# A change to a kernel

A Trainium2 kernel in raw Bass. Each change is traced through the code before it is run; then its result is given, and at the end why.

## The inputs

From the reference program:

~~~python
kernel_name = 'mk_gnn_resnorm_d2_gnn_r8_ef6e15'
~~~

The reference program's inputs, by name, type and shape:

~~~text
x: float32 [6250, 128]
src: int32 [206250]
dst: int32 [206250]
edge_type_8: int32 [206250]
edge_weight: float32 [206250]
L0_gnn_rel_emb: float32 [8, 128, 128]
L1_gnn_W_msg: float32 [128, 128]
L1_gnn_b_msg: float32 [128]
L1_gnn_W_att: float32 [256, 1]
L1_gnn_b_att: float32 [1]
L1_gnn_W_ih: float32 [384, 128]
L1_gnn_b_ih: float32 [384]
L1_gnn_W_hh: float32 [384, 128]
L1_gnn_b_hh: float32 [384]
L1_gnn_gamma: float32 [128]
L1_gnn_beta: float32 [128]
~~~

## The kernel

This version passes the check below. Parts that the changes do not touch are left out, as marked.

~~~python
import concourse.bass as bass
from concourse import mybir
# ... lines 3 to 9 stand in the diff
ACT = mybir.ActivationFunctionType
AX = mybir.AxisListType
P = 128
NODES = 6250
FEAT = 128
RELS = 8
EDGES = 206250
EPS = 1e-5
TILES = 13
GROUP = TILES * P
GROUPS = -(-EDGES // GROUP)
LAST_EDGES = EDGES - (GROUPS - 1) * GROUP
SLOTS = 4
ROUNDS = GROUPS // SLOTS
WINDOW = 58
WINDOWS = -(-NODES // WINDOW)
BLOCKS = -(-NODES // P)
LAST_ROWS = NODES - (BLOCKS - 1) * P
PADDED = BLOCKS * P
SUM_COLS = PADDED + WINDOW
CHUNK = 448
# ... lines 31 to 53 stand in the diff
    with ctx:
        def sb(name, shape, dt=F32):
            return ctx.enter_context(nc.sbuf_tensor(name, shape, dt))
        def sem(name):
# ... lines 58 to 64 stand in the diff
        ones = sb("ones", [P, P])
        window_iota_i = sb("window_iota_i", [P, WINDOW], I32)
# ... lines 67 to 84 left out
        sums_t = node_space[:, PADDED:]
        att_rows = sb("att_rows", [P, SUM_COLS])
# ... lines 87 to 113 stand in the diff
        out_slots = sb("out_slots", [P, 4, MSG_ROW])
        stats = sb("stats", [P, BLOCKS, 6])
# ... lines 116 to 121 left out
        miss = sb("miss", [P, TILES + 1])
# ... lines 123 to 129 stand in the diff
        raw_dst_big = att_rows[:, 2 * GROUP:3 * GROUP]
        raw_key = raw_dst_big
# ... lines 132 to 147 stand in the diff
        ident_made = sem("ident_made")
        consts_made = sem("consts_made")
        consts_cast = sem("consts_cast")
        prep_step = sem("prep_step")
        diag_ready = sem("diag_ready")
# ... lines 153 to 159 stand in the diff
        edges_turned = sem("edges_turned")
# ... lines 161 to 173 left out
        sums_clear = sem("sums_clear")
        gathers_begun = sem("gathers_begun")
        class GatherSems:
            def __init__(self, tag, slots):
                self.words_here = [sem(f"words_here_{tag}{s}") for s in range(slots)]
                self.rows_here = [sem(f"rows_here_{tag}{s}") for s in range(slots)]
                self.sigmoids_ready = sem(f"sigmoids_ready_{tag}")
                self.shifted = sem(f"shifted_{tag}")
# ... lines 182 to 206 stand in the diff
        sum_turned = sem("sum_turned")
# ... lines 208 to 216 left out
        msg_biased = sem("msg_biased")
        msg_stored = [sem(f"msg_stored{s}") for s in range(4)]
        att_mm = sem("att_mm")
        att_copied = sem("att_copied")
        att_end_clear = sem("att_end_clear")
# ... lines 222 to 236 left out
        y_stats = sem("y_stats")
# ... lines 238 to 247 stand in the diff
                    body(r * 4 + s, r, s)
            body(BLOCKS - 1, (BLOCKS - 1) // 4, 0)
        def msg_block(i):
            return row_space[:, columns(i, MSG_ALL)]
        def columns(i, width):
            return slice(i * width, (i + 1) * width) if isinstance(i, int) else bass.ds(i * width, width)
        def by_case(engine, windows_fit, every):
            case_value = engine.value_load(case_i[0:1, 0:1], min_val=0, max_val=1)
            with engine.If(case_value < 1):
# ... lines 257 to 267 stand in the diff
                         edge_table[:, columns(g, WORD_COLS)]).then_inc(here, 16)
        @block.sync
        def _(sp):
            sp.wait_ge(pads_set, 5)
# ... lines 272 to 285 left out
            sp.dma_start(edge_table, edge_words.rearrange("p g w t -> p (g w t)")).then_inc(words_stored, 16)
            over_blocks(sp, load_x)
            sp.wait_ge(words_stored, 16)
            def words_layer0():
# ... lines 290 to 297 stand in the diff
                    with sp.Fori(0, GROUPS) as g:
                        sp.wait_ge(sems.added, g * WINDOWS + 1)
                        load_words(sp, g, 0, sems.words_here[0])
                return run
            by_case(sp, words_layer0, words_all(0))
            def load_xa(i, r, s):
                sp.wait_ge(rows_added, i + 1)
# ... lines 305 to 329 stand in the diff
                sp.dma_start(out[bass.ds(i * P, rows), :], out_slots[0:rows, s, 0:FEAT])\
# ... lines 331 to 335 left out
        def _(pool):
# ... lines 337 to 346 left out
            pool.affine_select(out=ident[:, :], in_=ident[:, :], compare_op=ALU.not_equal, fill=1.0,
                               base=0, pattern=[[-1, P]], channel_multiplier=1).then_inc(ident_made, 1)
# ... lines 349 to 367 stand in the diff
                pool.sem_inc(gathers_begun, 1)
                for t in range(TILES):
                    pool.indirect_dma_start(
                        out=gathered[:, s, t, 0:width], out_offset=None, in_=table,
# ... lines 372 to 388 stand in the diff
                    with pool.Fori(0, GROUPS) as g:
                        pool.wait_ge(sems.words_here[0], (g + 1) * 16)
                        gather_group(table, width, ROWS_WORD + layer, 0, sems.rows_here[0])
                return run
            for s in range(4):
                pool.wait_ge(rel_stored[s], 16 * ((BLOCKS - 1) // 4 + (2 if s == 0 else 1)))
            pool.wait_ge(base_ready, 1)
# ... lines 396 to 411 stand in the diff
                act.sem_inc(msg_stored[s], 16)
                act.sem_inc(out_stored[s], 16)
# ... lines 414 to 434 left out
            def evacuate(i, r, s):
# ... lines 436 to 441 left out
                rows = LAST_ROWS if isinstance(i, int) and i == BLOCKS - 1 else P
                act.dma_start(rel_table[bass.ds(i * P, rows), :], table_slots[0:rows, s, :])\
                   .then_inc(rel_stored[s], 16)
# ... lines 445 to 460 stand in the diff
            by_case(act, counts_layer0, nothing)
# ... lines 462 to 481 left out
            with act.Fori(0, CHUNKS) as j:
                act.wait_ge(att_mm, j + 1)
                nc.scalar.activation(att_rows[:, bass.ds(j * CHUNK, CHUNK)], psum[:, 4, 0:CHUNK], ACT.Copy)\
# ... lines 485 to 520 stand in the diff
                    with act.Fori(0, WINDOWS) as w:
                        act.wait_ge(sems.rows_here[0], (g + 1) * (16 * TILES))
                        act.wait_ge(sems.added, g * WINDOWS + w + 1)
                        for t in range(TILES):
                            last = nc.scalar.activation(
# ... lines 526 to 555 left out
        def _(pe):
            pe.sem_inc(rel_mm, 2)
            pe.sem_inc(x_turned, 4)
            pe.sem_inc(sum_turned, 2)
# ... lines 560 to 570 stand in the diff
            for n in range(2):
                last = nc.tensor.matmul(psum[:, 7, n * GROUPS:(n + 1) * GROUPS], ones[0:GROUPS, :],
# ... lines 573 to 617 left out
            def sum_group(s, half, bank, sems):
                for t in range(TILES):
                    last = nc.tensor.matmul(psum[:, bank, 0:WINDOW], gathered[:, s, t, 0:FEAT],
# ... lines 621 to 627 stand in the diff
                        pe.wait_ge(sems.rows_here[s], (r + 1) * (16 * TILES))
# ... lines 629 to 693 stand in the diff
                    with pe.Fori(0, GROUPS) as g:
                        with pe.Fori(0, WINDOWS) as w:
                            pe.wait_ge(sems.rows_here[0], (g + 1) * (16 * TILES))
# ... lines 697 to 712 left out
            def multiply_x1(i, r, s):
                pe.wait_ge(x1_slot, i + 1)
                pe.wait_ge(msg_biased, i + 3)
# ... lines 716 to 732 stand in the diff
                nc.tensor.matmul(psum[:, 4, 0:CHUNK], att_dst_rep[:, :], nodes_t[:, bass.ds(j * CHUNK, CHUNK)],
# ... lines 734 to 758 left out
        def _(dve):
# ... lines 760 to 762 left out
            dve.sem_inc(rows_added, 4)
            dve.sem_inc(msg_biased, 4)
            dve.sem_inc(att_copied, 1)
# ... lines 766 to 775 stand in the diff
            v.memset(raw_dst_big.bitcast(I32)[96:P, tail], 1 << 20).then_inc(pads_set, 1)
            v.memset(raw_dst.bitcast(I32)[96:P, tail], int(NO_MATCH)).then_inc(pads_set, 1)
            v.memset(raw_src[96:P, tail], 0.0).then_inc(pads_set, 1)
            v.memset(raw_type[96:P, tail], 0.0).then_inc(pads_set, 1)
            v.memset(raw_weight[96:P, tail], 0.0).then_inc(pads_set, 1)
            dve.wait_ge(consts_made, 4)
            v.tensor_copy(window_iota[:, :], window_iota_i[:, :]).then_inc(consts_cast, 1)
            v.tensor_copy(window_start[:, :], window_start_i[:, :]).then_inc(consts_cast, 1)
            g = slice(0, GROUPS)
            steps = [0]
            def step(*instructions):
                for instruction in instructions:
# ... lines 788 to 816 left out
            step(v.scalar_tensor_tensor(raw_type[g, :], raw_src[g, :], float(RELS), raw_type.bitcast(I32)[g, :],
                                        ALU.mult, ALU.add))
            dve.wait_ge(base_spread, 1)
# ... lines 820 to 829 stand in the diff
            v.tensor_sub(tiles(raw_key), tiles(raw_key),
# ... lines 831 to 837 stand in the diff
            v.tensor_add(gate_bias[:, :], b_ih_c[:, 0:2], b_hh_c[:, 0:2])
            v.tensor_scalar(att_dst_rep[:, :], ones[:, :], att_dst[:, 0:1], None, ALU.mult)\
# ... lines 840 to 860 left out
            def select_tile(layer, t, s, half, places):
                if layer == 0:
                    return v.tensor_scalar(select[:, half, t, :], window_iota[:, :], places[:, t:t + 1],
# ... lines 864 to 876 stand in the diff
                        dve.wait_ge(sems.words_here[s], (r + 1) * 16)
                        dve.wait_ge(sems.summed, g + 1)
# ... lines 879 to 926 stand in the diff
                    with dve.Fori(0, GROUPS) as g:
                        with dve.Fori(0, WINDOWS) as w:
                            dve.wait_ge(sems.words_here[0], (g + 1) * 16)
                            done = g * WINDOWS + w
# ... lines 931 to 937 left out
                            for t in range(TILES):
                                last = select_tile(layer, t, 0, 0, in_window)
                            last.then_inc(sems.select_ready, 1)
                            dve.wait_ge(sems.summed, done + 1)
                            to = sums_t[:, bass.ds(w * WINDOW, WINDOW)]
                            v.tensor_add(to, to, psum[:, 0, 0:WINDOW]).then_inc(sems.added, 1)
                return run
            dve.wait_ge(key_iota_made, 1)
            v.tensor_copy(key_iota, key_iota_i).then_inc(consts_cast, 1)
            dve.wait_ge(consts_cast, 3)
            dve.wait_ge(sums_clear, 1)
            by_case(dve, layer0, sweep_all(0))
# ... lines 950 to 982 left out
            def bias_messages(i, r, s):
                dve.wait_ge(msg_mm, i + 3)
                v.tensor_add(msg_block(i), psum[:, 2 + s % 2, 0:MSG_ALL], table_bias[:, :])\
# ... lines 986 to 1014 stand in the diff
            def update(j, half, valid):
                cols = bass.ds(j * CHUNK, CHUNK)
                slot = gru[:, half, :, :]
# ... lines 1018 to 1083 left out
~~~

## The check

Each version is built for the chip and then run in the instruction-level simulator with its race detector on. The run must end, and the outputs must be finite and agree with the reference within bounds. A version can fail by a data race, a semaphore race, a deadlock, NaN or inf, wrong values, a read of memory that it has not written, or a refusal by the build. The simulator fills memory that was never written with NaN and refuses most reads of bytes that still belong to an earlier tile. The race detector takes semaphore waits and drains, with what follows from them, as order. Queue order serves between TensorE's matmuls and transposes, except in the row-tile case below; on another engine it does not order a compute instruction's write after an earlier compute instruction's read, whatever the distance. It also counts as data races, when nothing orders them, two engines on one PSUM bank and 32-partition quadrant, reads included; two matmuls from different row tiles of one tiling mode into one bank and quadrant; and two Pool instructions in which different Q7 cores both read or both write the same 16 partitions, the cores being counted from each operand's start partition. A wait on an engine's compute instruction covers its earlier compute instructions. Most reads of SBUF or PSUM bytes last written under another tensor's name are refused, padding included.

## Change 1, to the kernel above

~~~diff
--- before.py
+++ after.py
@@ -3,7 +3,6 @@
 from contextlib import ExitStack
 F32 = mybir.dt.float32
 I32 = mybir.dt.int32
-BF16 = mybir.dt.bfloat16
 F16 = mybir.dt.float16
 U32 = mybir.dt.uint32
 ALU = mybir.AluOpType
@@ -31,23 +30,25 @@
 CHUNKS = PADDED // CHUNK
 MSG_ROW = FEAT + 1
 MSG_ALL = FEAT + 2
-DENSE = 3
-HI_CHUNK = 8
-HI_CHUNKS = -(-BLOCKS // HI_CHUNK)
-BANK_COLS = HI_CHUNK * WINDOW
-STEPS = DENSE * HI_CHUNKS
+PANEL = 8
+PANELS = -(-GROUPS // PANEL)
+LAST_PANEL = GROUPS - (PANELS - 1) * PANEL
+CHUNK_BLOCKS = 7
+COUNT_CHUNKS = BLOCKS // CHUNK_BLOCKS
+BANK_BLOCKS = 8
+BANKS = -(-BLOCKS // BANK_BLOCKS)
+BANK_COLS = BANK_BLOCKS * WINDOW
+PANEL_COLS = PANEL * WINDOW
 TILE_WINDOW = 16
 KEYS = BLOCKS * TILE_WINDOW
 TILE_START = [min(max(round(P * NODES / EDGES * t) - 5, 0), WINDOW - TILE_WINDOW) for t in range(TILES)]
-SPLITS = 3
-P_ROW = 32
-PQ = P_ROW + SPLITS * HI_CHUNK
-HOT_SLOTS = 3
+HOT_SLOTS = 4
 WORDS = 6
 ROWS_WORD = 4
 COUNT_COLS = BLOCKS * WINDOW
 NO_MATCH = -1.0
-assert TILE_START[-1] + TILE_WINDOW == WINDOW and ROUNDS % 2 == 1 and ROUNDS * SLOTS == GROUPS and (BLOCKS - 1) % 4 == 0 and CHUNKS * CHUNK == PADDED
+assert TILE_START[-1] + TILE_WINDOW == WINDOW and PANELS % 2 == 0 and COUNT_CHUNKS * CHUNK_BLOCKS == BLOCKS
+assert ROUNDS * SLOTS == GROUPS and (BLOCKS - 1) % 4 == 0 and CHUNKS * CHUNK == PADDED
 def build(nc, x, src, dst, edge_type, edge_weight, rel_emb, w_msg, b_msg, w_att, b_att, w_ih, b_ih,
           w_hh, b_hh, gamma, beta, out):
     ctx = ExitStack()
@@ -58,7 +59,7 @@
             return ctx.enter_context(nc.semaphore(name))
         rel_table = nc.dram_tensor("rel_table", (NODES, RELS * FEAT), F32, kind="Internal").ap()
         rel_table_rows = rel_table.rearrange("n (r f) -> (n r) f", r=RELS)
-        count_table = nc.dram_tensor("count_table", (ROUNDS * DENSE, P, COUNT_COLS), F16, kind="Internal").ap()
+        count_table = nc.dram_tensor("count_table", (GROUPS, P, COUNT_COLS), F16, kind="Internal").ap()
         edge_table = nc.dram_tensor("edge_table", (P, GROUPS * WORDS * TILES), I32, kind="Internal").ap()
         msg_table = nc.dram_tensor("msg_table", (NODES, MSG_ROW), F32, kind="Internal").ap()
         ident = sb("ident", [P, P])
@@ -87,27 +88,25 @@
         row_space = sb("row_space", [P, BLOCKS * MSG_ALL])
         node_rows = row_space[:, 0:PADDED]
         msg_rows = row_space[:, :].rearrange("p (b m) -> p b m", b=BLOCKS)
-        gathered = sb("gathered", [P, SLOTS, TILES, MSG_ROW])
+        stage_space = sb("stage_space", [P, COUNT_CHUNKS * CHUNK_BLOCKS * PANEL_COLS // 2])
+        gather_space = stage_space[:, 0:SLOTS * TILES * MSG_ROW]
+        gathered = gather_space.rearrange("p (s t m) -> p s t m", s=SLOTS, t=TILES)
+        counts_out_slots = stage_space[:, SLOTS * TILES * MSG_ROW:SLOTS * TILES * MSG_ROW + COUNT_COLS]\
+            .bitcast(F16).rearrange("p (s n) -> p s n", s=2)
+        counts = stage_space[:, :].bitcast(F16).rearrange("p (c g n) -> p c g n", c=COUNT_CHUNKS, g=PANEL)
         words = sb("words", [P, SLOTS, WORDS, TILES], I32)
         words_f = words[:, :, :, :].bitcast(F32)
         edge_words = node_space[:, 0:GROUPS * WORDS * TILES].bitcast(I32)\
             .rearrange("p (g w t) -> p g w t", g=GROUPS, w=WORDS)
-        counts = sb("counts", [P, DENSE, COUNT_COLS], F16)
-        factors = sb("factors", [P, HI_CHUNKS, BANK_COLS])
+        factors = sb("factors", [P, CHUNK_BLOCKS, PANEL_COLS])
         hot_space = factors[:, :, :].rearrange("p c n -> p (c n)").bitcast(F16)
         key_hot = hot_space[:, 0:HOT_SLOTS * KEYS].rearrange("p (s n) -> p s n", s=HOT_SLOTS)
         lo_hot = hot_space[:, HOT_SLOTS * KEYS:HOT_SLOTS * (KEYS + P)].rearrange("p (s n) -> p s n", s=HOT_SLOTS)
         key_iota = hot_space[:, HOT_SLOTS * (KEYS + P):HOT_SLOTS * (KEYS + P) + KEYS]
-        parts = sb("parts", [P, SPLITS, 2, HI_CHUNKS * HI_CHUNK], BF16)
-        rests = sb("rests", [P, 2, 2, BLOCKS])
-        pq_cols = sb("pq_cols", [P, HI_CHUNKS, PQ], BF16)
-        pq_t = sb("pq_t", [PQ, HI_CHUNKS, P], BF16)
-        q_parts = sb("q_parts", [SPLITS, SUM_COLS], BF16)
-        pq_moving = sb("pq_moving", [PQ, DENSE, BANK_COLS], BF16)
+        q_panel = sb("q_panel", [P, 2, PANEL_COLS])
         tile_starts = sb("tile_starts", [P, TILES])
         in_window = sb("in_window", [P, TILES])
         select = sb("select", [P, 2, TILES, WINDOW])
-        ident_bf16 = sb("ident_bf16", [P, P], BF16)
         x_slots = sb("x_slots", [P, 4, FEAT])
         block_slots = sb("block_slots", [P, 2, P])
         block_slots2 = sb("block_slots2", [P, 2, P])
@@ -123,7 +122,7 @@
         diag = sb("diag", [P, 2, GROUPS])
         case = sb("case", [P, 2])
         group_base = sb("group_base", [P, 1])
-        base_row = sb("base_row", [P, GROUPS + 2 + SLOTS], I32)
+        base_row = sb("base_row", [P, PANEL + GROUPS], I32)
         case_i = sb("case_i", [P, 1], I32)
         raw_src = att_rows[:, 0:GROUP]
         raw_type = att_rows[:, GROUP:2 * GROUP]
@@ -132,16 +131,15 @@
         raw_dst = row_space[:, 0:GROUP]
         raw_weight = row_space[:, GROUP:2 * GROUP]
         raw_lo = row_space[:, 2 * GROUP:3 * GROUP]
-        gather_space = gathered[:, :, :, :].rearrange("p s t m -> p (s t m)")
         w_rows = gather_space[:, 4 * RELS * FEAT:4 * RELS * FEAT + 6 * FEAT].rearrange("p (w g f) -> p w g f", w=2, g=3)
         w_ih_rows = w_rows[:, 0, :, :]
         w_hh_rows = w_rows[:, 1, :, :]
         gru = gather_space[:, 0:12 * CHUNK].rearrange("p (s n c) -> p s n c", s=2, n=6)
-        key_iota_i = counts[:, 0, 0:2 * KEYS].bitcast(I32)
+        key_iota_i = gather_space[:, 5 * RELS * FEAT:5 * RELS * FEAT + KEYS].bitcast(I32)
+        assert 5 * RELS * FEAT + KEYS <= SLOTS * TILES * MSG_ROW
         table_slots = gather_space[:, 0:4 * RELS * FEAT]\
             .rearrange("p (s m) -> p s m", s=4)
         psum = ctx.enter_context(nc.psum_tensor("psum", [P, 8, 512], F32))
-        psum_bf16 = psum[:, :, :].bitcast(BF16)
         pads_set = sem("pads_set")
         raw_here = sem("raw_here")
         weights_here = sem("weights_here")
@@ -153,7 +151,7 @@
         base_spread = sem("base_spread")
         base_ready = sem("base_ready")
         starts_made = sem("starts_made")
-        moving_made = sem("moving_made")
+        base_clear = sem("base_clear")
         key_iota_made = sem("key_iota_made")
         bias_clear = sem("bias_clear")
         planes_ready = sem("planes_ready")
@@ -182,25 +180,18 @@
                 self.select_ready = sem(f"select_ready_{tag}")
                 self.summed = sem(f"summed_{tag}")
                 self.added = sem(f"added_{tag}")
-        one_window = [GatherSems(f"one{layer}_", slots) for layer, slots in ((0, SLOTS), (1, 2))]
+        one_window = GatherSems("one", SLOTS)
         all_windows = [GatherSems(f"all{layer}_", 1) for layer in range(2)]
         hot_ready = sem("hot_ready")
         hot_used = sem("hot_used")
         counts_out = sem("counts_out")
-        counts_stored = [sem(f"counts_stored{s}") for s in range(DENSE)]
-        parts_step = sem("parts_step")
-        pq_cols_ready = sem("pq_cols_ready")
-        q_turned = sem("q_turned")
-        q_copied = sem("q_copied")
-        pq_turned = sem("pq_turned")
-        pq_copied = sem("pq_copied")
-        counts_here = [sem(f"counts_here{s}") for s in range(DENSE)]
-        moving_ready = sem("moving_ready")
-        att_summed = sem("att_summed")
-        att_squashed = sem("att_squashed")
+        counts_stored = [sem(f"counts_stored{s}") for s in range(2)]
+        counts_here = [sem(f"counts_here{c}") for c in range(COUNT_CHUNKS)]
+        q_ready = sem("q_ready")
+        sigmoids_ready = sem("sigmoids_ready")
         factors_ready = sem("factors_ready")
         factors_used = sem("factors_used")
-        dense_summed = sem("dense_summed")
+        panel_added = sem("panel_added")
         sweep_done = [sem(f"sweep_done{layer}") for layer in range(2)]
         xa_here = [sem(f"xa_here{s}") for s in range(4)]
         sum_block = sem("sum_block")
@@ -238,10 +229,8 @@
         out_ready = sem("out_ready")
         out_stored = [sem(f"out_stored{s}") for s in range(4)]
         block = ctx.enter_context(nc.Block())
-        def chunk_width(c):
-            return min(HI_CHUNK, BLOCKS - c * HI_CHUNK) * WINDOW
-        def chunk_cols(c):
-            return slice(c * HI_CHUNK * WINDOW, c * HI_CHUNK * WINDOW + chunk_width(c))
+        def bank_width(c):
+            return min(BANK_BLOCKS, BLOCKS - c * BANK_BLOCKS) * WINDOW
         def over_blocks(engine, body):
             with engine.Fori(0, (BLOCKS - 1) // 4) as r:
                 for s in range(4):
@@ -257,11 +246,12 @@
                 windows_fit()
             with engine.Else():
                 every()
-        def over_rounds(engine, body):
-            with engine.Fori(0, ROUNDS // 2) as q:
+        def over_panels(engine, body):
+            with engine.Fori(0, PANELS // 2 - 1) as turn:
                 for parity in range(2):
-                    body(q * 2 + parity, q, parity)
-            body(ROUNDS - 1, ROUNDS // 2, 0)
+                    body(turn * 2 + parity, turn, parity, PANEL)
+            body(PANELS - 2, PANELS // 2 - 1, 0, PANEL)
+            body(PANELS - 1, PANELS // 2 - 1, 1, LAST_PANEL)
         WORD_COLS = WORDS * TILES
         def load_words(sp, g, s, here):
             sp.dma_start(words[:, s, :, :].rearrange("p w t -> p (w t)"),
@@ -290,8 +280,8 @@
                 with sp.Fori(0, ROUNDS) as r:
                     for s in range(SLOTS):
                         g = r * SLOTS + s
-                        sp.wait_ge(one_window[0].added, g + 1)
-                        load_words(sp, g, s, one_window[0].words_here[s])
+                        sp.wait_ge(one_window.added, g + 1)
+                        load_words(sp, g, s, one_window.words_here[s])
             def words_all(layer):
                 sems = all_windows[layer]
                 def run():
@@ -305,25 +295,26 @@
                 rows = LAST_ROWS if isinstance(i, int) and i == BLOCKS - 1 else P
                 sp.dma_start(x_slots[0:rows, s, :], x[bass.ds(i * P, rows), :]).then_inc(xa_here[s], 16)
             over_blocks(sp, load_xa)
-            def store_messages(i, r, s):
-                sp.wait_ge(msg_biased, i + 5)
-                rows = LAST_ROWS if isinstance(i, int) and i == BLOCKS - 1 else P
-                sp.dma_start(msg_table[bass.ds(i * P, rows), :], msg_block(i)[0:rows, 0:MSG_ROW])\
-                  .then_inc(msg_stored[s], 16)
-            over_blocks(sp, store_messages)
-            def loads_layer1():
-                for s in range(DENSE):
-                    sp.wait_ge(counts_stored[s], 16 * (ROUNDS + 1))
-                def loads(r, q, parity):
-                    sems = one_window[1]
-                    sp.wait_ge(sems.summed, r + 1)
-                    load_words(sp, r * SLOTS + DENSE, parity, sems.words_here[parity])
-                    for s in range(DENSE):
-                        sp.wait_ge(factors_ready, r * STEPS + HI_CHUNKS * (s + 1))
-                        counts_from = count_table[bass.ds(r * DENSE + s, 1), :, :].rearrange("a p n -> (a p) n")
-                        sp.dma_start(counts[:, s, :], counts_from).then_inc(counts_here[s], 16)
-                over_rounds(sp, loads)
-            by_case(sp, loads_layer1, words_all(1))
+            def counts_layer1():
+                for s in range(2):
+                    sp.wait_ge(counts_stored[s], 16 * (2 * ROUNDS + 1))
+                def load_counts(k, turn, parity, groups):
+                    for c in range(COUNT_CHUNKS):
+                        sp.wait_ge(factors_ready, k * BLOCKS + (c + 1) * CHUNK_BLOCKS)
+                        cols = slice(c * CHUNK_BLOCKS * WINDOW, (c + 1) * CHUNK_BLOCKS * WINDOW)
+                        counts_from = count_table[bass.ds(k * PANEL, groups), :, cols]
+                        sp.dma_start(counts[:, c, 0:groups, :], counts_from.rearrange("g p n -> p g n"))\
+                          .then_inc(counts_here[c], 16)
+                over_panels(sp, load_counts)
+            def tables_layer1():
+                sp.wait_ge(msg_biased, BLOCKS + 4)
+                def store_messages(i, r, s):
+                    rows = LAST_ROWS if isinstance(i, int) and i == BLOCKS - 1 else P
+                    sp.dma_start(msg_table[bass.ds(i * P, rows), :], msg_block(i)[0:rows, 0:MSG_ROW])\
+                      .then_inc(msg_stored[s], 16)
+                over_blocks(sp, store_messages)
+                words_all(1)()
+            by_case(sp, counts_layer1, tables_layer1)
             def store_out(i, r, s):
                 sp.wait_ge(out_ready, i + 1)
                 rows = LAST_ROWS if isinstance(i, int) and i == BLOCKS - 1 else P
@@ -349,19 +340,7 @@
             for t in range(TILES):
                 last = pool.memset(tile_starts[:, t:t + 1], float(TILE_START[t]))
             last.then_inc(starts_made, 1)
-            pool.memset(pq_moving[:, :, :], 0.0).then_inc(moving_made, 1)
-            for part in range(SPLITS):
-                pool.wait_ge(moving_made, part + 1)
-                pool.affine_select(out=pq_moving[:, :, :], in_=pq_moving[:, :, :], compare_op=ALU.not_equal,
-                                   fill=1.0, base=-(P_ROW + part * HI_CHUNK),
-                                   pattern=[[0, DENSE], [-1, HI_CHUNK], [0, WINDOW]],
-                                   channel_multiplier=1).then_inc(moving_made, 1)
-            pool.memset(pq_cols[:, :, :], 0.0).then_inc(moving_made, 1)
-            pool.wait_ge(moving_made, SPLITS + 2)
-            pool.memset(pq_cols[:, :, 0:SPLITS], 1.0).then_inc(moving_made, 1)
-            pool.memset(parts[:, :, :, :], 0.0).then_inc(moving_made, 1)
-            pool.memset(q_parts[:, PADDED:SUM_COLS], 0.0).then_inc(moving_made, 1)
-            pool.memset(base_row[:, :], 0).then_inc(moving_made, 1)
+            pool.memset(base_row[:, :], 0).then_inc(base_clear, 1)
             pool.wait_ge(words_stored, 16)
             pool.memset(sums_t[:, :], 0.0).then_inc(sums_clear, 1)
             def gather_group(table, width, plane, s, rows_here):
@@ -372,17 +351,11 @@
                         in_offset=bass.IndirectOffsetOnAxis(ap=words[:, s, plane, t:t + 1].bitcast(U32),
                                                             axis=0)).then_inc(rows_here, 16)
             def gather_layer0():
-                sems = one_window[0]
+                sems = one_window
                 with pool.Fori(0, ROUNDS) as r:
                     for s in range(SLOTS):
                         pool.wait_ge(sems.words_here[s], (r + 1) * 16)
                         gather_group(rel_table_rows, FEAT, ROWS_WORD, s, sems.rows_here[s])
-            def gather_layer1():
-                sems = one_window[1]
-                def gather(r, q, parity):
-                    pool.wait_ge(sems.words_here[parity], (q + 1) * 16)
-                    gather_group(msg_table, MSG_ROW, ROWS_WORD + 1, parity, sems.rows_here[parity])
-                over_rounds(pool, gather)
             def gather_all(layer, table, width):
                 sems = all_windows[layer]
                 def run():
@@ -396,16 +369,30 @@
             by_case(pool, gather_layer0, gather_all(0, rel_table_rows, FEAT))
             pool.wait_ge(rows_added, BLOCKS + 4)
             pool.memset(sums_t[:, :], 0.0).then_inc(sums_clear, 1)
-            for s in range(4):
-                pool.wait_ge(msg_stored[s], 16 * ((BLOCKS - 1) // 4 + (2 if s == 0 else 1)))
-            by_case(pool, gather_layer1, gather_all(1, msg_table, MSG_ROW))
+            def q_windows():
+                def fill(k, turn, parity, groups):
+                    pool.wait_ge(sigmoids_ready, (k + 1) * BLOCKS)
+                    for i in range(groups):
+                        base = pool.value_load(base_row[0:1, bass.ds(k * PANEL + PANEL + i, 1)], min_val=0,
+                                               max_val=NODES - 1)
+                        last = pool.tensor_copy(q_panel[:, parity, i * WINDOW:(i + 1) * WINDOW],
+                                                att_rows[:, bass.ds(base, WINDOW)])
+                    last.then_inc(q_ready, 1)
+                pool.wait_ge(att_copied, CHUNKS + 1)
+                pool.wait_ge(att_end_clear, 1)
+                over_panels(pool, fill)
+            def gather_messages():
+                for s in range(4):
+                    pool.wait_ge(msg_stored[s], 16 * ((BLOCKS - 1) // 4 + (2 if s == 0 else 1)))
+                gather_all(1, msg_table, MSG_ROW)()
+            by_case(pool, q_windows, gather_messages)
         @block.scalar
         def _(act):
             act.sem_inc(rel_act, 2)
             act.sem_inc(x1_copied, 2)
             act.sem_inc(counts_out, 1)
-            act.sem_inc(att_squashed, 3)
-            for s in range(DENSE):
+            act.sem_inc(sigmoids_ready, 2 * BLOCKS)
+            for s in range(2):
                 act.sem_inc(counts_stored[s], 16)
             for s in range(4):
                 act.sem_inc(rel_stored[s], 16)
@@ -445,16 +432,18 @@
             over_blocks(act, evacuate)
             def counts_layer0():
                 with act.Fori(0, ROUNDS) as r:
-                    for s in range(DENSE):
-                        act.wait_ge(hot_used, r * (DENSE * TILES) + TILES * (s + 1) + HOT_SLOTS)
-                        act.wait_ge(counts_stored[s], (r + 1) * 16)
-                        for c in range(HI_CHUNKS):
+                    for s in range(SLOTS):
+                        g = r * SLOTS + s
+                        act.wait_ge(hot_used, g * TILES + TILES + HOT_SLOTS)
+                        act.wait_ge(counts_stored[s % 2], (r * 2 + s // 2 + 1) * 16)
+                        for c in range(BANKS):
                             last = nc.scalar.activation(
-                                counts[:, s, chunk_cols(c)], psum[:, 1 + c, 0:chunk_width(c)], ACT.Copy)
+                                counts_out_slots[:, s % 2, c * BANK_COLS:c * BANK_COLS + bank_width(c)],
+                                psum[:, 1 + c, 0:bank_width(c)], ACT.Copy)
                         last.then_inc(counts_out, 1)
-                        act.wait_ge(counts_out, r * DENSE + s + 2)
-                        counts_to = count_table[bass.ds(r * DENSE + s, 1), :, :].rearrange("a p n -> (a p) n")
-                        act.dma_start(counts_to, counts[:, s, :]).then_inc(counts_stored[s], 16)
+                        act.wait_ge(counts_out, g + 2)
+                        act.dma_start(count_table[bass.ds(g, 1), :, :].rearrange("a p n -> (a p) n"),
+                                      counts_out_slots[:, s % 2, :]).then_inc(counts_stored[s % 2], 16)
             def nothing():
                 act.nop()
             act.wait_ge(base_ready, 1)
@@ -485,36 +474,16 @@
                   .then_inc(att_copied, 1)
             act.wait_ge(att_copied, CHUNKS + 1)
             act.wait_ge(att_end_clear, 1)
-            def fill_moving(n, slot):
-                base = act.value_load(base_row[0:1, bass.ds(n, 1)], min_val=0, max_val=NODES - 1)
-                nc.scalar.activation(
-                    pq_moving[0:SPLITS, slot, :].rearrange("k (h w) -> k h w", h=HI_CHUNK),
-                    q_parts[:, bass.ds(base, WINDOW)].rearrange("k (h w) -> k h w", h=1)
-                    .broadcast_to((SPLITS, HI_CHUNK, WINDOW)), ACT.Copy).then_inc(moving_ready, 1)
             def sigmoids_layer1():
-                sems = one_window[1]
-                act.wait_ge(q_copied, HI_CHUNKS)
-                fill_moving(2, 0)
-                def squash(r, q, parity):
-                    base = act.value_load(base_row[0:1, bass.ds(r * SLOTS + DENSE + 2, 1)], min_val=0,
-                                          max_val=NODES - 1)
-                    for j in range(STEPS):
-                        s, c = divmod(j, HI_CHUNKS)
-                        if c == 2:
-                            fill_moving(r * SLOTS + (s + 3 if s < 2 else 6), (s + 1) % DENSE)
-                        act.wait_ge(att_summed, r * STEPS + j + 1)
-                        act.wait_ge(factors_used, r * STEPS + j + 1)
-                        nc.scalar.activation(factors[:, c, 0:chunk_width(c)],
-                                             psum[:, 4 + j % 3, 0:chunk_width(c)], ACT.Sigmoid)\
-                          .then_inc(att_squashed, 1)
-                        if j < TILES:
-                            if j == 0:
-                                act.wait_ge(sems.rows_here[parity], (q + 1) * (16 * TILES))
-                                act.wait_ge(sems.summed, r + 2)
-                            nc.scalar.activation(select[:, 0, j, :], att_rows[:, bass.ds(base, WINDOW)],
-                                                 ACT.Sigmoid, bias=gathered[:, parity, j, FEAT:MSG_ROW])\
-                              .then_inc(sems.sigmoids_ready, 1)
-                over_rounds(act, squash)
+                act.wait_ge(msg_biased, BLOCKS + 4)
+                def squash(k, turn, parity, groups):
+                    act.wait_ge(q_ready, k + 1)
+                    for b in range(BLOCKS):
+                        act.wait_ge(factors_used, k * BLOCKS + b + 1)
+                        nc.scalar.activation(factors[:, b % CHUNK_BLOCKS, 0:groups * WINDOW],
+                                             q_panel[:, parity, 0:groups * WINDOW], ACT.Sigmoid,
+                                             bias=msg_rows[:, b, FEAT:MSG_ROW]).then_inc(sigmoids_ready, 1)
+                over_panels(act, squash)
             def sigmoids_all():
                 sems = all_windows[1]
                 with act.Fori(0, GROUPS) as g:
@@ -560,11 +529,9 @@
             pe.sem_inc(x1_turned, 2)
             pe.sem_inc(msg_mm, 2)
             pe.sem_inc(y_turned, 2)
-            for layer in range(2):
-                pe.sem_inc(one_window[layer].summed, 2)
+            pe.sem_inc(one_window.summed, 2)
             pe.sem_inc(hot_used, HOT_SLOTS)
-            pe.sem_inc(factors_used, HI_CHUNKS)
-            pe.sem_inc(dense_summed, 1)
+            pe.sem_inc(factors_used, CHUNK_BLOCKS)
             pe.wait_ge(ident_made, 2)
             pe.wait_ge(consts_made, 4)
             pe.wait_ge(diag_ready, 2)
@@ -621,7 +588,7 @@
                                             select[:, half, t, :], start=(t == 0), stop=(t == TILES - 1))
                 last.then_inc(sems.summed, 1)
             def products_layer0():
-                sems = one_window[0]
+                sems = one_window
                 with pe.Fori(0, ROUNDS) as r:
                     for s in range(SLOTS):
                         g = r * SLOTS + s
@@ -629,65 +596,30 @@
                         pe.wait_ge(sems.added, g + SLOTS)
                         pe.wait_ge(sems.select_ready, g + 3)
                         sum_group(s, s % 2, 0, sems)
-                        if s < DENSE:
-                            pe.wait_ge(counts_out, r * DENSE + s + 1)
-                            for t in range(TILES):
-                                n = s * TILES + t
-                                pe.wait_ge(hot_ready, r * (DENSE * TILES) + n + 1)
-                                count_tile(t, n % HOT_SLOTS)
+                        pe.wait_ge(counts_out, g + 1)
+                        for t in range(TILES):
+                            pe.wait_ge(hot_ready, g * TILES + t + 1)
+                            count_tile(t, (s * TILES + t) % HOT_SLOTS)
             def count_tile(t, slot):
-                for c in range(HI_CHUNKS):
-                    blocks = min(HI_CHUNK, BLOCKS - c * HI_CHUNK)
-                    to = psum[:, 1 + c, 0:BANK_COLS].rearrange("p (h w) -> p h w", h=HI_CHUNK)
-                    keys = slice(c * HI_CHUNK * TILE_WINDOW, (c * HI_CHUNK + blocks) * TILE_WINDOW)
+                for c in range(BANKS):
+                    blocks = min(BANK_BLOCKS, BLOCKS - c * BANK_BLOCKS)
+                    to = psum[:, 1 + c, 0:BANK_COLS].rearrange("p (h w) -> p h w", h=BANK_BLOCKS)
+                    keys = slice(c * BANK_BLOCKS * TILE_WINDOW, (c * BANK_BLOCKS + blocks) * TILE_WINDOW)
                     last = nc.tensor.matmul(
                         to[:, 0:blocks, TILE_START[t]:TILE_START[t] + TILE_WINDOW], lo_hot[:, slot, :],
                         key_hot[:, slot, keys].rearrange("p (h w) -> p h w", h=blocks),
                         start=(t == 0), stop=(t == TILES - 1), skip_group_check=True)
                 last.then_inc(hot_used, 1)
-            def add_att(r, j):
-                s, c = divmod(j, HI_CHUNKS)
-                if c == 0:
-                    pe.wait_ge(moving_ready, r * DENSE + s + 1)
-                pe.wait_ge(att_squashed, r * STEPS + j + 1)
-                nc.tensor.matmul(psum[:, 4 + j % 3, 0:chunk_width(c)], pq_t[:, c, :],
-                                 pq_moving[:, s, 0:chunk_width(c)], start=True, stop=True)\
-                  .then_inc(att_summed, 1)
-            def multiply_messages(r, j):
-                s, c = divmod(j, HI_CHUNKS)
-                if c == 0:
-                    pe.wait_ge(one_window[1].added, r * SLOTS + (2, 3, 5)[s])
-                pe.wait_ge(factors_ready, r * STEPS + j + 1 + STEPS)
-                blocks = min(HI_CHUNK, BLOCKS - c * HI_CHUNK)
-                for h in range(blocks):
-                    b = c * HI_CHUNK + h
-                    last = nc.tensor.matmul(psum[:, s, 0:WINDOW], msg_rows[:, b, 0:FEAT],
-                                            factors[:, c, h * WINDOW:(h + 1) * WINDOW],
-                                            start=(b == 0), stop=(b == BLOCKS - 1))
-                last.then_inc(factors_used, 1)
             def products_layer1():
-                sems = one_window[1]
-                pe.wait_ge(pq_copied, 1)
-                add_att(0, 0)
-                add_att(0, 1)
-                def steps(last_round):
-                    def body(r, q, parity):
-                        for j in range(STEPS):
-                            if j + 2 < STEPS:
-                                add_att(r, j + 2)
-                            elif not last_round:
-                                add_att(r + 1, j + 2 - STEPS)
-                            multiply_messages(r, j)
-                            if j == TILES:
-                                pe.wait_ge(sems.rows_here[parity], (q + 1) * (16 * TILES))
-                                pe.wait_ge(sems.select_ready, r + 1)
-                                pe.wait_ge(sems.added, r * SLOTS + 4)
-                                sum_group(parity, 0, 3, sems)
-                    return body
-                with pe.Fori(0, ROUNDS // 2) as q:
-                    for parity in range(2):
-                        steps(False)(q * 2 + parity, q, parity)
-                steps(True)(ROUNDS - 1, ROUNDS // 2, 0)
+                pe.wait_ge(msg_biased, BLOCKS + 4)
+                def multiply(k, turn, parity, groups):
+                    pe.wait_ge(panel_added, k * PANEL + 1)
+                    for b in range(BLOCKS):
+                        pe.wait_ge(factors_ready, (k + 1) * BLOCKS + b + 1)
+                        nc.tensor.matmul(psum[:, parity, 0:groups * WINDOW], msg_rows[:, b, 0:FEAT],
+                                         factors[:, b % CHUNK_BLOCKS, 0:groups * WINDOW],
+                                         start=(b == 0), stop=(b == BLOCKS - 1)).then_inc(factors_used, 1)
+                over_panels(pe, multiply)
             def sum_all(layer):
                 sems = all_windows[layer]
                 def run():
@@ -716,17 +648,6 @@
                 nc.tensor.matmul(psum[:, 2 + s % 2, 0:MSG_ALL], block_slots2[:, s % 2, :], table_w[:, :],
                                  start=True, stop=True).then_inc(msg_mm, 1)
             over_blocks(pe, multiply_x1)
-            pe.wait_ge(pq_cols_ready, 1)
-            for c in range(HI_CHUNKS):
-                pe.wait_ge(q_copied, c) if c >= 1 else None
-                for b in range(c * HI_CHUNK, min((c + 1) * HI_CHUNK, BLOCKS)):
-                    last = nc.tensor.transpose(psum_bf16[0:SPLITS, 5, (b % HI_CHUNK) * P:(b % HI_CHUNK + 1) * P],
-                                               parts[:, :, 1, b], ident_bf16[:, :])
-                last.then_inc(q_turned, 1)
-            for c in range(HI_CHUNKS):
-                last = nc.tensor.transpose(psum_bf16[0:PQ, 7, c * P:(c + 1) * P], pq_cols[:, c, :],
-                                           ident_bf16[:, :])
-            last.then_inc(pq_turned, 1)
             pe.wait_ge(rep_ready, 1)
             with pe.Fori(0, CHUNKS) as j:
                 pe.wait_ge(att_copied, j + 1)
@@ -766,10 +687,11 @@
             dve.sem_inc(h_ready, 2)
             dve.sem_inc(y_block, 2)
             dve.sem_inc(y_copied, 2)
-            dve.sem_inc(one_window[0].select_ready, 2)
-            dve.sem_inc(factors_ready, STEPS)
+            dve.sem_inc(one_window.select_ready, 2)
+            dve.sem_inc(one_window.added, SLOTS)
+            dve.sem_inc(factors_ready, BLOCKS)
+            dve.sem_inc(panel_added, 1)
             for layer in range(2):
-                dve.sem_inc(one_window[layer].added, SLOTS)
                 dve.sem_inc(all_windows[layer].added, 1)
             tail = slice(LAST_EDGES, GROUP)
             v.memset(table_bias[:, MSG_ROW:MSG_ALL], 0.0).then_inc(bias_clear, 1)
@@ -820,10 +742,10 @@
             step(v.tensor_reduce(case[:, 0:1], psum[:, 7, GROUPS:2 * GROUPS], AX.X, ALU.max))
             step(v.tensor_scalar(case[:, 1:2], case[:, 0:1], 0.0, None, ALU.is_le),
                  v.tensor_scalar(case[:, 0:1], case[:, 0:1], 0.0, None, ALU.is_gt))
-            dve.wait_ge(moving_made, SPLITS + 6)
+            dve.wait_ge(base_clear, 1)
             step(v.tensor_mul(group_base[g, :], group_lo, case[g, 1:2]),
                  v.tensor_copy(case_i[:, :], case[:, 0:1]),
-                 v.tensor_scalar(base_row[:, 2:2 + GROUPS], psum[:, 7, 0:GROUPS], case[:, 1:2], None, ALU.mult))
+                 v.tensor_scalar(base_row[:, PANEL:PANEL + GROUPS], psum[:, 7, 0:GROUPS], case[:, 1:2], None, ALU.mult))
             step(v.tensor_scalar(raw_dst[g, :], raw_dst[g, :], group_base[g, :], None, ALU.subtract))
             step(v.scalar_tensor_tensor(raw_key[g, :], raw_key.bitcast(I32)[g, :], float(TILE_WINDOW),
                                         raw_dst[g, :], ALU.mult, ALU.add))
@@ -831,7 +753,6 @@
                          starts.rearrange("g (t e) -> g t e", e=1).broadcast_to((GROUPS, TILES, P)))\
              .then_inc(planes_ready, 1)
             dve.drain().then_inc(base_ready, 1)
-            v.tensor_copy(ident_bf16[:, :], ident[:, :])
             dve.wait_ge(gates_turned, 1)
             v.tensor_copy(w_ih_t[:, :, :].rearrange("p g o -> p (g o)"), psum[:, 5, 0:3 * P])
             v.tensor_copy(w_hh_t[:, :, :].rearrange("p g o -> p (g o)"), psum[:, 6, 0:3 * P])
@@ -864,13 +785,13 @@
                                            words_f[:, s, 1, t:t + 1], ALU.is_equal, ALU.mult)
                 return v.scalar_tensor_tensor(select[:, half, t, :], window_iota[:, :], places[:, t:t + 1],
                                               select[:, half, t, :], ALU.is_equal, ALU.mult)
-            def add_window(entry, bank, sems, done):
+            def add_window(entry, columns_from, added, done):
                 base = dve.value_load(base_row[0:1, bass.ds(entry, 1)], min_val=0, max_val=NODES - 1)
-                dve.wait_ge(sems.added, done + SLOTS)
+                dve.wait_ge(added, done)
                 to = sums_t[:, bass.ds(base, WINDOW)]
-                v.tensor_add(to, to, psum[:, bank, 0:WINDOW]).then_inc(sems.added, 1)
+                v.tensor_add(to, to, columns_from).then_inc(added, 1)
             def layer0():
-                sems = one_window[0]
+                sems = one_window
                 with dve.Fori(0, ROUNDS) as r:
                     for s in range(SLOTS):
                         g = r * SLOTS + s
@@ -879,48 +800,38 @@
                         for t in range(TILES):
                             last = select_tile(0, t, s, s % 2, words_f[:, s, 0, :])
                         last.then_inc(sems.select_ready, 1)
-                        for t in range(TILES if s < DENSE else 0):
-                            n = s * TILES + t
-                            dve.wait_ge(hot_used, r * (DENSE * TILES) + n + 1)
-                            v.tensor_scalar(key_hot[:, n % HOT_SLOTS, :], key_iota, words_f[:, s, 2, t:t + 1],
+                        for t in range(TILES):
+                            slot = (s * TILES + t) % HOT_SLOTS
+                            dve.wait_ge(hot_used, g * TILES + t + 1)
+                            v.tensor_scalar(key_hot[:, slot, :], key_iota, words_f[:, s, 2, t:t + 1],
                                             None, ALU.is_equal)
-                            v.tensor_scalar(lo_hot[:, n % HOT_SLOTS, :], key_iota[:, 0:P],
+                            v.tensor_scalar(lo_hot[:, slot, :], key_iota[:, 0:P],
                                             words_f[:, s, 3, t:t + 1], None, ALU.is_equal).then_inc(hot_ready, 1)
                         dve.wait_ge(sems.summed, g + 3)
-                        add_window(g + 2, 0, sems, g)
+                        add_window(g + PANEL, psum[:, 0, 0:WINDOW], sems.added, g + SLOTS)
             def layer1():
-                sems = one_window[1]
-                v.memset(psum[:, DENSE - 1, 0:WINDOW], 0.0).then_inc(sums_clear, 1)
+                v.memset(psum[:, 1, 0:PANEL_COLS], 0.0).then_inc(sums_clear, 1)
                 dve.wait_ge(sums_clear, 3)
-                def add_dense(r, s, k):
-                    back = s == DENSE - 1
-                    dve.wait_ge(factors_used, r * STEPS + HI_CHUNKS * (1 if back else s + 2))
-                    add_window(r * SLOTS + (0 if back else s + 2), s, sems, r * SLOTS + k)
-                def scale(r, q, parity):
-                    for j in range(STEPS):
-                        s, c = divmod(j, HI_CHUNKS)
-                        dve.wait_ge(att_squashed, r * STEPS + j + 4)
-                        dve.wait_ge(counts_here[s], (r + 1) * 16)
-                        v.tensor_mul(factors[:, c, 0:chunk_width(c)], factors[:, c, 0:chunk_width(c)],
-                                     counts[:, s, chunk_cols(c)]).then_inc(factors_ready, 1)
-                        if j < TILES:
-                            if j == 0:
-                                dve.wait_ge(sems.words_here[parity], (q + 1) * 16)
-                            dve.wait_ge(sems.sigmoids_ready, r * TILES + j + 1)
-                            tile = select_tile(1, j, parity, 0, words_f[:, parity, 0, :])
-                            if j == TILES - 1:
-                                tile.then_inc(sems.select_ready, 1)
-                        if j == 1:
-                            add_dense(r, 2, 0)
-                        elif j == 8:
-                            add_dense(r, 0, 1)
-                        elif j == 15:
-                            add_dense(r, 1, 2)
-                        elif j == 17:
-                            dve.wait_ge(sems.summed, r + 3)
-                            add_window(r * SLOTS + DENSE + 2, 3, sems, r * SLOTS + 3)
-                over_rounds(dve, scale)
-                add_dense(ROUNDS, 2, 0)
+                def scale(k, turn, parity, groups):
+                    for b in range(BLOCKS):
+                        c = b // CHUNK_BLOCKS
+                        factor = factors[:, b % CHUNK_BLOCKS, 0:groups * WINDOW]\
+                            .rearrange("p (g w) -> p g w", g=groups)
+                        cols = slice(b % CHUNK_BLOCKS * WINDOW, (b % CHUNK_BLOCKS + 1) * WINDOW)
+                        if b % CHUNK_BLOCKS == 0:
+                            dve.wait_ge(counts_here[c], (k + 1) * 16)
+                        dve.wait_ge(sigmoids_ready, (k + 2) * BLOCKS + b + 1)
+                        v.tensor_mul(factor, factor, counts[:, c, 0:groups, cols]).then_inc(factors_ready, 1)
+                        if b in range(3, 3 + 2 * PANEL, 2):
+                            add_before(k, (b - 3) // 2, 1 - parity)
+                def add_before(k, i, bank):
+                    if i == 0:
+                        dve.wait_ge(factors_used, k * BLOCKS + CHUNK_BLOCKS)
+                    add_window(k * PANEL + i, psum[:, bank, i * WINDOW:(i + 1) * WINDOW], panel_added,
+                               k * PANEL + i + 1)
+                over_panels(dve, scale)
+                for i in range(LAST_PANEL):
+                    add_before(PANELS, i, 1)
             def sweep_all(layer):
                 sems = all_windows[layer]
                 def run():
@@ -986,29 +897,6 @@
                  .then_inc(msg_biased, 1)
             over_blocks(dve, bias_messages)
             v.memset(att_rows[:, PADDED:SUM_COLS], 0.0).then_inc(att_end_clear, 1)
-            dve.wait_ge(msg_biased, BLOCKS + 4)
-            dve.wait_ge(moving_made, SPLITS + 6)
-            rest = msg_rows[:, :, FEAT:MSG_ALL].rearrange("p b a -> p a b")
-            for part in range(SPLITS):
-                v.tensor_copy(parts[:, part, :, 0:BLOCKS], rest).then_inc(parts_step, 1)
-                dve.wait_ge(parts_step, 2 * part + 1)
-                if part < SPLITS - 1:
-                    v.tensor_sub(rests[:, part, :, :], rest, parts[:, part, :, 0:BLOCKS]).then_inc(parts_step, 1)
-                    dve.wait_ge(parts_step, 2 * part + 2)
-                    rest = rests[:, part, :, :]
-            for part in range(SPLITS):
-                at = P_ROW + part * HI_CHUNK
-                last = v.tensor_copy(pq_cols[:, :, at:at + HI_CHUNK],
-                                     parts[:, part, 0, :].rearrange("p (c h) -> p c h", c=HI_CHUNKS))
-            last.then_inc(pq_cols_ready, 1)
-            for c in range(HI_CHUNKS):
-                nodes = slice(c * HI_CHUNK * P, min((c + 1) * HI_CHUNK, BLOCKS) * P)
-                dve.wait_ge(q_turned, c + 1)
-                v.tensor_copy(q_parts[:, nodes], psum_bf16[0:SPLITS, 5, 0:nodes.stop - nodes.start])\
-                 .then_inc(q_copied, 1)
-            dve.wait_ge(pq_turned, 1)
-            v.tensor_copy(pq_t[:, :, :].rearrange("k c n -> k (c n)"), psum_bf16[0:PQ, 7, 0:HI_CHUNKS * P])\
-             .then_inc(pq_copied, 1)
             dve.wait_ge(sums_clear, 2)
             by_case(dve, layer1, sweep_all(1))
             dve.drain().then_inc(sweep_done[1], 1)
~~~

### Trace

1. Hunks in order.
- Constants: PANEL=8, PANELS=16, LAST_PANEL=4, CHUNK_BLOCKS=7, COUNT_CHUNKS=7, HOT_SLOTS 3 to 4. BF16 and the P/Q split constants go.
- `count_table` now has one entry per group, 124 in all.
- Buffers: `stage_space` carries `gathered`, `counts_out_slots` and `counts`. `factors` is reshaped, `q_panel` is new, and the bf16 buffers go.
- `base_row` is offset by PANEL. `key_iota_i` moves from `counts` to `gather_space`.
- Semaphores: `one_window` becomes a single object. `counts_here` has 7, `counts_stored` has 2, and `q_ready`, `sigmoids_ready`, `panel_added` and `base_clear` are new.
- SP loads counts per panel, and stores messages only in the other case.
- Pool loses the `pq_moving` setup and fills `q_panel`.
- ACT stores counts for every group and applies the sigmoid per block.
- PE counts every group and multiplies into banks 0 and 1.
- DVE makes hot rows for every group, scales per block, adds the previous panel, and loses the bf16 preparation.

2. Shapes. GROUPS = 124 and BLOCKS = 49. `stage_space` is 7*7*464/2 = 11368 fp32. `gather_space` is 4*13*129 = 6708. `counts_out_slots` is 6708:9550, which as F16 is 5684 = 2*2842. `counts` has 22736/(7*8) = 406 = 7*58 columns. The hot space needs 4*912+784 = 4432 F16 of 6496. Every view fits. The new buffers take 45472+3712 bytes, while the removed ones took about 63600, so space shrinks.

3. Layer 0 counts. The sum over `t` goes to banks 1 to 7, and bank 0 keeps the window sum. PE waits `counts_out >= g + 1` (primed 1), so it starts group g after group g-1 has been evacuated. ACT waits `hot_used >= g*13 + 13 + 4`, with prime 4, which is all of group g. DVE waits `hot_used >= g*13+t+1`; with prime 4, tile n waits for tile n-4, its slot's last user. `(s*TILES+t) % 4` equals the global index mod 4, because a round has 52 tiles. This closes.

4. Output slots. Slot s%2 at g = 4r+s waits `(r*2 + s//2 + 1)*16`. At r=0, s=2 that is 32: the prime plus the store of g=0. The last value is 16 + 62*16 = 16*63, and SP waits `16 * (2*ROUNDS + 1)` = 16*63. This closes.

5. Layer 1 counts loads. `factors_ready` is primed 49. Panel k, chunk c waits k*49+(c+1)*7, which means chunk c of panel k-1 has been scaled. DVE waits `counts_here[c] >= (k+1)*16`, with one DMA per chunk and panel. The last panel loads groups 120 to 123, and 124 entries exist. This closes.

6. Layer 1 pipeline. ACT at (k,b) waits `factors_used >= k*49+b+1`, prime 7, so the use seven blocks earlier is done. 49 is a multiple of 7, so slots continue across panels. DVE waits `sigmoids_ready >= (k+2)*49+b+1`, prime 98, exactly the b-th sigmoid. PE waits `factors_ready >= (k+1)*49+b+1`, exact as well. The Pool refill of panel k waits (k+1)*49; for k=2 that is 147 = 98+49, so panel 0 has been read. This closes.

7. Window adds. `add_before(k, i)` uses entry 8k+i, which is group 8(k-1)+i. At k=0 the entries are zeros, and the source is bank 1, cleared by `v.memset(psum[:, 1, 0:PANEL_COLS], 0.0)`. For k=1 PE waits `panel_added >= 9` = 1+8 before it writes bank 1. DVE waits `factors_used >= k*49+7`, so all of panel k-1 is in its bank. At k=15 all eight of panel 14 are added, then four entries with bank 1, the parity of panel 15. Could this DVE read meet PE on one bank? PE is in bank `parity` and DVE in `1 - parity`; this closes.

8. Pool reads `att_rows` after `att_copied` and `att_end_clear`, both SBUF operands, with q widths of 58 into 464. Base bounds stop at 6249+58 = 6307, inside 6330. This closes.

9. The new place of `key_iota_i`. It is `gather_space[:, 5120:5904]`. `table_slots` ends at 4096 and `w_rows` at 4864, so those two do not overlap it. `gathered` covers the whole range: slot s begins at 1677s, so slot 3 is 5031:6708 and its rows contain 5120:5904. Who orders the first gather into slot 3 after DVE's read of the iota?

10. The read is `v.tensor_copy(key_iota, key_iota_i).then_inc(consts_cast, 1)`, issued on DVE well after `dve.drain().then_inc(base_ready, 1)` and just before `by_case(dve, layer0, ...)`. The write is Pool's `indirect_dma_start(out=gathered[:, s, t, 0:width]...)` with r=0, s=3. Pool waits before it: `rel_stored[s]`, `base_ready >= 1`, then `words_here[3] >= 16`.

11. Each wait is followed back. `base_ready` comes from a drain that precedes the iota copy. `rel_stored` comes from ACT's stores of tables multiplied by PE; printed lines give it no tie to the later copy, which is DVE's last work before layer 0. `words_here[3]` comes from SP after `one_window.added >= 4`, already met by `dve.sem_inc(one_window.added, SLOTS)` at DVE's start. `consts_cast >= 3` is waited on by DVE in the printed lines, and Pool's printed path from `base_ready` into `gather_group` has no such wait.

12. Was this covered before? `key_iota_i` sat in `counts[:, 0, ...]`, first overwritten by ACT after `hot_used`, which needs `hot_ready`, which DVE raises after the iota copy. The move removes that chain. The columns 5120:5904 of slot 3 fall in tiles t=0 to 6 (129 columns each, 128 written), so bytes truly overlap. The indirect DMA write and the DVE read have no order between them. If the gather landed first, the iota would hold table rows.

13. The all-windows arm uses only slot 0 (0:1677), so the conflict needs the one-window arm, which drawn sorted destinations normally select. The `case` computation is partly left out, but the panel design presumes it.

14. Ranking: the counters, banks and shapes of layer 1 close. The first fault met is in layer 0, on the seven or so gathers of group 3 against the read of `key_iota_i`. It is unordered on every schedule, so the detector should report it before any value is compared. A hidden wait in the left-out parts of SP, ACT or PE could only help through a link to the iota copy (`consts_cast` 3) or to later DVE work, which looks unlikely. The forecast is a data race.

Verdict before the run: it fails with a data race (chance of passing: 13 in 100).

### Result

The version failed with a data race.

~~~text
RaceCondition: Single-core race (core 0)
WRITE(stage_space) without proper synchronization with prior op READ(stage_space) which is DVE instruction #150, but this WRITE is only synchronized with DVE instructions through #149. The current op is SDMA packets on SWDGE queue 0 (qPoolDynamic) engines 0,1,2,3,4,5,6,7,8,9,10,11,12,13,14,15 (#39 on engine 0).
Prior Instruction I-4567 : DVE TensorCopy wait:S[key_iota_made]>=1 out=[dt.float16@factors_set+3648:[[6496, 128], [1, 784]]] in=[dt.int32@stage_space_set+5120:[[11368, 128], [1, 784]]]  update:S[consts_cast]++1
Current Instruction I-735 :  PL DMACopy out=[dt.float32@stage_space_set+5031:[[11368, 128], [1, 128]]] in=[dt.float32@rel_table_set:[[128, 50000], [1, 128]], dt.uint32@words_set+286:[[312, 128], [1, 1]], R[Pool_last_index_733]] queue=qPoolDynamic mode=Copy oob_is_err=True cce_op=AluOpType.bypass single_packet=False ant_dge_precooked=False  update:S[rows_here_one3]+=16
~~~

## Trying a fix

Steps 9 to 12 found this fault. The WRITE is the gather at `stage_space` 5031, the start of slot 3; the READ is DVE #150, the copy of `key_iota_i` from 5120. Pool is ordered only through #149, so it needs `consts_cast` at 3 before `gather_layer0` fills that slot.

~~~diff
--- before.py
+++ after.py
@@ -353,4 +353,5 @@
             def gather_layer0():
                 sems = one_window
+                pool.wait_ge(consts_cast, 3)
                 with pool.Fori(0, ROUNDS) as r:
                     for s in range(SLOTS):
~~~

Three DVE copies raise `consts_cast`, the iota copy last, so a wait for 3 orders every slot 3 gather after the read. The copy needs `key_iota_made`, which Pool likely raises earlier, so a deadlock is unlikely. A left-out DVE wait on `gathers_begun` before the copy would be one. The larger risk is a second fault in layer 1, where `counts`, `gathered` and `gru` share `stage_space`; the printed waits there appear to close. Chance of passing: 80 in 100.

The patched version passed the check.

The run confirms that a Pool wait for `consts_cast` at 3 removes the race and that no second fault shows; the patched version was not run on a chip. The patch cures the fault. It also orders the gathers of slots 0 to 2, which end at 5031 and need no such wait, after the copy; a wait before the slot 3 gather alone would likely do, but that was not run. That Pool raises `key_iota_made` earlier was a guess at left-out lines, and the passing run met no deadlock.

## Why change 1 failed

The deciding rule comes from the check: a write after a read on another engine is ordered by semaphore waits and drains, with what follows from them. A wait on the read, or, for a compute read, on a later compute instruction of the reading engine, covers the read. A drain issued before the read does not.

Before the change the chain from `hot_ready` through `hot_used` gave that order.

A chip is exposed too: the Trainium skill's architecture page says engines synchronize only through semaphores and unsynced access to the same memory is a real hazard.

The trace in hindsight. The forecast of the trace was right, and steps 9 to 12 decided it.

Recounted: 11368, 6708, 9550, 406, 4432 of 6496, 16*63, 147 = 98+49, and tiles t=0 to 6 (columns 89:873 of slot 3) all hold.

Step 13 rested on the partly left-out `case` computation and a guess about the inputs; the message names `rows_here_one3`, so the one-window arm is the one reported. Step 14's doubt about a hidden wait is settled too, since the known order stopped one instruction short of the copy. The layer 1 closings of steps 5 to 8 are supported by the patched version, which passed with those lines unchanged.

To carry over. When a change moves a one-time staging buffer under memory that a DMA or another engine later fills, find the last read of the old contents and check that each overlapping write is ordered after it, by a wait on that read or, for a compute read, on a later compute instruction or drain of its engine, directly or through a chain of waits.
